# Loading and squaring of the per-chunk `e` tiles in the CIN kernel, decoupled from the `xa` chunk buffers

A Trainium2 kernel in Tile, reviewed for correctness before it was run.

## The reference

~~~python
import numpy as np
import jax
import jax.numpy as jnp
def _softmax(x, axis=-1):
    return jax.nn.softmax(x, axis=axis)
def _gelu(x):
    return jax.nn.gelu(x, approximate=True)
def _silu(x):
    return jax.nn.silu(x)
def _sigmoid(x):
    return jax.nn.sigmoid(x)
def _layernorm(x, axis=-1, eps=1e-5):
    m = jnp.mean(x, axis=axis, keepdims=True)
    v = jnp.var(x, axis=axis, keepdims=True)
    return (x - m) / jnp.sqrt(v + eps)
def _scatter_add(tgt, idx, src, axis=0):
    return tgt.at[idx].add(src)
def _segment_sum(src, seg, n):
    return jax.ops.segment_sum(src, seg, n)
kernel_name = 'mk_rec_standalone_d1_rec_5a0562'
def setup_inputs(seed: int = 0):
    np.random.seed(seed)
    _w = jnp.asarray
    def _rec_inputs():
        import jax
        import jax.numpy as jnp
        _rk = jax.random.key(seed)
        r_x = -0.000520686 + 1.00062 * jax.random.normal(jax.random.fold_in(_rk, 1), (1024, 64, 16), jnp.float32)
        return r_x
    r_x = _rec_inputs()
    def _L0_rec_setup():
        import jax, jax.numpy as jnp
        import numpy as np
        B, F, E = (2048, 64, 16)
        CROSS = [128, 128, 128]
        def _cin_forward(x, Ws, bs, fc_w, fc_b, split_half=True):
            x0 = x
            h = x
            xs = []
            n = len(Ws)
            for i in range(n):
                z = jnp.einsum('bfe,bge->bfge', x0, h)
                Bn, f0, fh, e = z.shape
                z = z.reshape(Bn, f0 * fh, e)
                y = jnp.einsum('oc,bce->boe', Ws[i], z) + bs[i][None, :, None]
                if split_half and i != n - 1:
                    half = y.shape[1] // 2
                    x_i, h = (y[:, :half, :], y[:, half:, :])
                else:
                    x_i, h = (y, y)
                xs.append(x_i)
            pooled = jnp.sum(jnp.concatenate(xs, axis=1), axis=2)
            return pooled @ fc_w.T + fc_b
        key = jax.random.key(seed)
        ks = jax.random.split(key, 16)
        x = jax.random.normal(ks[0], (B, F, E), dtype=jnp.float32)
        prev = F
        ws, bs = ([], [])
        fc_in = 0
        for i, out_ch in enumerate(CROSS):
            in_ch = F * prev
            s = 1.0 / np.sqrt(in_ch)
            ws.append(jax.random.uniform(ks[1 + 2 * i], (out_ch, in_ch), jnp.float32, -s, s))
            bs.append(jax.random.uniform(ks[2 + 2 * i], (out_ch,), jnp.float32, -s, s))
            if i != len(CROSS) - 1:
                out_ch //= 2
            prev = out_ch
            fc_in += prev
        sfc = 1.0 / np.sqrt(fc_in)
        fc_w = jax.random.uniform(ks[10], (1, fc_in), jnp.float32, -sfc, sfc)
        fc_b = jax.random.uniform(ks[11], (1,), jnp.float32, -sfc, sfc)
        return {'x': x, 'W0': ws[0], 'b0': bs[0], 'W1': ws[1], 'b1': bs[1], 'W2': ws[2], 'b2': bs[2], 'fc_w': fc_w, 'fc_b': fc_b}
    _L0_rec_all = _L0_rec_setup()
    _L0_rec_in = {k: v for k, v in _L0_rec_all.items() if k in ('W0', 'b0', 'W1', 'b1', 'W2', 'b2', 'fc_w', 'fc_b', )}
    del _L0_rec_all
    return {
        "r_x": r_x,
        "L0_rec_W0": _L0_rec_in["W0"],
        "L0_rec_b0": _L0_rec_in["b0"],
        "L0_rec_W1": _L0_rec_in["W1"],
        "L0_rec_b1": _L0_rec_in["b1"],
        "L0_rec_W2": _L0_rec_in["W2"],
        "L0_rec_b2": _L0_rec_in["b2"],
        "L0_rec_fc_w": _L0_rec_in["fc_w"],
        "L0_rec_fc_b": _L0_rec_in["fc_b"],
    }
def reference(r_x, L0_rec_W0, L0_rec_b0, L0_rec_W1, L0_rec_b1, L0_rec_W2, L0_rec_b2, L0_rec_fc_w, L0_rec_fc_b):
    import jax
    import jax.numpy as jnp
    def _L0_rec_ref(x, W0, b0, W1, b1, W2, b2, fc_w, fc_b):
        import jax, jax.numpy as jnp
        import numpy as np
        B, F, E = (2048, 64, 16)
        CROSS = [128, 128, 128]
        def _cin_forward(x, Ws, bs, fc_w, fc_b, split_half=True):
            x0 = x
            h = x
            xs = []
            n = len(Ws)
            for i in range(n):
                z = jnp.einsum('bfe,bge->bfge', x0, h)
                Bn, f0, fh, e = z.shape
                z = z.reshape(Bn, f0 * fh, e)
                y = jnp.einsum('oc,bce->boe', Ws[i], z) + bs[i][None, :, None]
                if split_half and i != n - 1:
                    half = y.shape[1] // 2
                    x_i, h = (y[:, :half, :], y[:, half:, :])
                else:
                    x_i, h = (y, y)
                xs.append(x_i)
            pooled = jnp.sum(jnp.concatenate(xs, axis=1), axis=2)
            return pooled @ fc_w.T + fc_b
        return _cin_forward(x, [W0, W1, W2], [b0, b1, b2], fc_w, fc_b)
    y = _L0_rec_ref(r_x, L0_rec_W0, L0_rec_b0, L0_rec_W1, L0_rec_b1, L0_rec_W2, L0_rec_b2, L0_rec_fc_w, L0_rec_fc_b)
    return y
~~~

## The kernel before

This version deadlocked:

~~~text
DeadlockException: Deadlock detected!
Tile xa_6_623 (needed by I-624, InstDMACopy from kernel.py::90) is waiting for a slot of tag 'xa' of pool 'xp' (bufs=3); all of that tag's slots are held by xa_2_503, xa_3_547, xa_7_595.
If the tiles on a line above must be live at the same time, raise bufs= for their tag or give some of them another tag.
  line 812, in kernel: with tile.TileContext(nc) as tc:
~~~

~~~python
from contextlib import ExitStack
import concourse.bass as bass
import concourse.tile as tile
from concourse import mybir
from concourse._compat import with_exitstack
F32 = mybir.dt.float32
AF = mybir.ActivationFunctionType
ALU = mybir.AluOpType
AX = mybir.AxisListType
F = 64
E = 16
B = 1024
CB = 32
N = CB * E
H2 = N // 2
CUT = 24
NCH = B // CB
NI = 4
NJ = 4
NT = NI * NJ
XR = 128 + NI
EXT = 96
HEAD = [2, 3, 0, 1]
NF = len(HEAD)
KEPT = HEAD[-2:]
NV = 200
SQ = slice(96, 128)
QS = 16.0
NZ = 14
SPAN = 31
NPAIR = NCH // 2 - 4
GROUPS = [(j, i) for j in range(2) for i in range(NI) if (j, i) != (1, 0)]
@with_exitstack
def cin_kernel(ctx, tc, xra, xrb, wh, w0r, w1h, w2t, wx1, wx0, vec, out):
    nc = tc.nc
    ctx.enter_context(tc.manual_schedule())
    const = ctx.enter_context(tc.tile_pool(name="const", bufs=1))
    xp = ctx.enter_context(tc.tile_pool(name="xp", bufs=3))
    sp = ctx.enter_context(tc.tile_pool(name="sp", bufs=2))
    ps = ctx.enter_context(tc.tile_pool(name="ps", bufs=2, space=bass.MemoryType.PSUM))
    dr = ctx.enter_context(tc.tile_pool(name="dr", bufs=1, space=bass.MemoryType.DRAM))
    halves = [slice(0, F), slice(F, 128)]
    def const_tile(name, shape):
        return const.tile(shape, F32, tag=name, name=name)
    blocks = [const_tile(f"z{n}", [128, NI, N]) for n in range(NZ)]
    vacant, left = list(range(NZ)), {}
    def take(uses=1):
        n = vacant.pop(0)
        left[n] = uses
        return n
    def used(n, times=1):
        left[n] -= times
        assert left[n] >= 0
        if left[n] == 0:
            vacant.append(n)
    def flat(n):
        return blocks[n].rearrange("p i n -> p (i n)")
    vs = const_tile("vs", [128, NV])
    nc.scalar.dma_start(out=vs, in_=vec)
    fc2, bh1, bh2 = vs[:, 0:1], vs[:, 1:2], vs[0:64, 2:3]
    bcol, fcol, fcb = vs[:, 3:5], vs[:, 5:7], vs[:, 7:8]
    w0ds, fcr = vs[:, 8:72], vs[:, 72:200]
    fv2 = const_tile("fv2", [128, 32])
    nc.scalar.activation(fv2, fc2.to_broadcast([128, 32]), AF.Identity, scale=QS)
    misc = ps.tile([128, N], F32, tag="acc", name="misc", bufs=4)
    zeros = nc.const_aps.tensor(0.0, [128, 128])
    for n in (128,) * 6 + (64,):
        nc.tensor.matmul(misc[:, 0:n], zeros, zeros[:, 0:n], start=True, stop=True)
    shift = const_tile("shift", [128, 96])
    nc.gpsimd.memset(shift, 0.0)
    for base in (0, 64, -64):
        nc.gpsimd.affine_select(
            out=shift, in_=shift, compare_op=ALU.not_equal, fill=1.0, base=base,
            pattern=[[-1, 96]], channel_multiplier=1,
        )
    ones = const_tile("ones", [128, 2])
    nc.gpsimd.memset(ones, 0.0)
    nc.gpsimd.memset(ones[0:64, 0:1], 1.0)
    nc.gpsimd.memset(ones[64:128, 1:2], 1.0)
    w_all = const_tile("w_all", [128, NT, 128])
    ws = const_tile("ws", [128, 5, 2 * NI, F])
    va, vb, v0 = (const_tile(n, [128, F]) for n in ("va", "vb", "v0"))
    res = const_tile("res", [128, 128])
    snaps = [const_tile(f"snap{n}", [128, N]) for n in range(4)]
    uu = const_tile("uu", [128, 2, N])
    xas, xbs, xxs, es = {}, {}, {}, {}
    def load_xa(c, at=slice(0, NI)):
        if c not in xas or at.start == 0:
            xas[c] = xp.tile([128, NI, N], F32, tag="xa", name=f"xa_{c}")
        nc.sync.dma_start(
            out=xas[c][:, at, :],
            in_=bass.AP(
                tensor=xra.tensor, offset=c * XR * N + at.start * N,
                ap=[[N, 128], [1, (at.stop - at.start) * N]],
            ),
        )
    def quarter(c, j):
        xbs.setdefault(c, {})[j] = xp.tile([128, N], F32, tag="xb", name=f"xb_{c}_{j}", bufs=9)
        return xbs[c][j]
    def load_xb(c, *js):
        for j in js or range(NJ):
            nc.sync.dma_start(out=quarter(c, j), in_=xrb[c, :, j, :])
    def load_e(c):
        es[c] = sp.tile([128, N], F32, tag="e", name=f"e_{c}", bufs=4)
        nc.sync.dma_start(out=es[c][halves[0]], in_=xra[c, 0:F])
    def load_xx(k):
        xxs[k] = sp.tile([128, N], F32, tag="xx", name=f"xx_{k}")
        for n in range(2):
            nc.sync.dma_start(out=xxs[k][halves[n]], in_=xra[2 * k + n, 0:F])
    def square(c):
        nc.scalar.activation(es[c][halves[1]], xas[c][halves[1], 0, :], AF.Square)
    def load_chunk(c):
        load_xa(c)
        load_xb(c)
    c0, c1, c2, c3 = HEAD
    w0b = take()
    w0t = blocks[w0b]
    w2b = [take(), take()]
    w2s = [flat(n) for n in w2b]
    w1b = take()
    w1s = flat(w1b)
    load_xa(c0, slice(0, 1))
    nc.sync.dma_start(out=w0t[:, 0, :], in_=wh)
    load_xa(c0, slice(1, 2))
    load_xa(c0, slice(2, 4))
    load_xa(c1, slice(0, 1))
    nc.sync.dma_start(out=w0t[:, 1:NJ, :], in_=w0r)
    load_xa(c1, slice(1, 4))
    w0s = [w0t[:, j, :].rearrange("p (i v g) -> p i v g", v=2, g=F) for j in range(NJ)]
    xb_gps = [quarter("gps", n) for n in range(2)]
    for k in range(2):
        nc.sync.dma_start(out=w2s[k], in_=w2t[k])
    nc.sync.dma_start(out=w1s, in_=w1h)
    load_xa(c2)
    load_xb(c2)
    def shifted(c, j, tag):
        xbs.setdefault(c, {})[j] = ps.tile(
            [128, N], F32, tag=tag, name=f"xp_{c}_{j}", bufs=4 if tag == "acc" else 2
        )
    def shift_pair(c, js):
        for r, j in enumerate(js):
            for h in range(2):
                at = 4 * (j + 1) + 16 * h
                nc.tensor.matmul(
                    xbs[c][j][halves[h]], shift[halves[r], at : at + F],
                    xas[c][halves[r], 0, :], start=True, stop=True,
                )
    for j, tag in enumerate(("y", "y", "set", "acc")):
        shifted(c0, j, tag)
    shift_pair(c0, (0, 1))
    shift_pair(c0, (2, 3))
    acc = const_tile("acc", [128, 2, NCH // 2, CB])
    hb = const_tile("hb", [128, NF // 2, N])
    accs, zs, ys, parts = {}, {}, {}, {}
    def new_acc(c, n=N, tag="acc"):
        if c == NCH - 1:
            parts[c] = [
                (ps.tile([128, cols.stop - cols.start], F32, tag=tag, name=f"acc_{c}_{n}", bufs=bufs), cols)
                for n, (tag, bufs, cols) in enumerate(
                    (("acc", 4, slice(0, E * CUT)), ("set", 2, slice(E * CUT, N)))
                )
            ]
            return
        accs[c] = ps.tile([128, n], F32, tag=tag, name=f"acc_{c}", bufs=4 if tag == "acc" else 2)
    def product(c, j, first=0, last=NI, engine=nc.vector, uses=1):
        if first == 0:
            zs[c, j] = take(uses)
        at = slice(first, last)
        engine.tensor_tensor(
            blocks[zs[c, j]][:, at, :], xas[c][:, at, :],
            xbs[c][j].unsqueeze(1).to_broadcast([128, last - first, N]), ALU.mult,
        )
    def pieces(c):
        return parts[c] if c in parts else [(accs[c], slice(0, N))]
    def half_contract(c, *js, last=None):
        for j in js:
            for i in range(NI):
                t = j * NI + i
                for n in range(2):
                    nc.tensor.matmul(
                        accs[c][halves[n]], w_all[:, t, 0:64],
                        blocks[zs[c, j]][:, i, n * H2 : (n + 1) * H2],
                        start=(t == 0), stop=(j == last and i == NI - 1),
                    )
            used(zs[c, j])
    def keep_h1(c):
        for n in range(2):
            nc.scalar.activation(
                hb[halves[c % 2], c // 2, n * H2 : (n + 1) * H2], accs[c][halves[n]],
                AF.Identity, bias=bh1[halves[n]],
            )
    def head_q_tile(k, j, i):
        t = j * NI + i
        for c in (2 * k, 2 * k + 1):
            nc.tensor.matmul(
                accs[c][halves[1 - c % 2]], w_all[:, t, 64:128], blocks[zs[c, j]][:, i, :],
                start=(t == 0), stop=False, skip_group_check=True,
            )
            used(zs[c, j])
    def factors(c, snap=3, which=slice(0, 1)):
        h = halves[c % 2]
        for acc_c, cols in pieces(c)[which]:
            q = snaps[snap][h, cols]
            nc.scalar.activation(
                q, acc_c[64 - h.start : 128 - h.start], AF.Identity, scale=1.0 / QS
            )
            if c in HEAD:
                hc = hb[h, c // 2, :]
                nc.vector.tensor_tensor(hc, acc_c[h], hc, ALU.add)
                nc.vector.tensor_tensor(uu[h, 0, :], hc, q, ALU.mult)
                continue
            nc.vector.scalar_tensor_tensor(
                uu[h, 0, cols], acc_c[h], bh1[h], q, ALU.add, ALU.mult
            )
    def x_v0x(k):
        nc.vector.scalar_tensor_tensor(uu[:, 1, :], ys[k], cx, xxs[k], ALU.add, ALU.mult)
    def sums(k, rows=slice(0, 128), of=slice(0, 2), half=slice(0, CB)):
        nc.vector.tensor_reduce(
            acc[rows, of, k, half],
            uu[rows, of, E * half.start : E * half.stop].rearrange("p k (b e) -> p k b e", e=E),
            AX.X,
            ALU.add,
        )
    def h1_weights(j, other=None):
        nc.vector.tensor_tensor(
            w_all[:, j * NI : (j + 1) * NI, 0:64], w0s[j][:, :, 0, :],
            w0s[j][:, :, 1, :] if other is None else other, ALU.add,
        )
    new_acc(c0, H2)
    w0p = ps.tile([128, 2, NI, F], F32, tag="set", name="w0p")
    w0q = misc.rearrange("p (j i g) -> p j i g", i=NI, g=F)
    w0o = [w0p[:, 0], w0p[:, 1], w0q[:, 0], w0q[:, 1]]
    nc.scalar.copy(w0o[0], w0s[0][:, :, 1, :])
    h1_weights(0, w0o[0])
    nc.scalar.copy(xb_gps[0], xbs[c0][1])
    xbs[c0][1] = xb_gps[0]
    for i in ((0, 2), (2, 3), (3, 4)):
        product(c0, 1, *i, engine=nc.gpsimd)
    product(c0, 0, 0, 1)
    product(c0, 0, 1, 2)
    product(c0, 0, 2, NI)
    nc.scalar.copy(w0o[1], w0s[1][:, :, 1, :])
    product(c0, 2, 0, 2)
    h1_weights(1, w0o[1])
    product(c0, 2, 2, NI)
    for j in (2, 3):
        nc.scalar.copy(w0o[j], w0s[j][:, :, 1, :])
    for j in (2, 3):
        h1_weights(j, w0o[j])
    used(w0b)
    half_contract(c0, 0)
    for j, tag in ((0, "y"), (3, "acc"), (1, "y"), (2, "set")):
        shifted(c1, j, tag)
    shift_pair(c1, (0, 3))
    half_contract(c0, 1)
    shift_pair(c1, (1, 2))
    new_acc(c1, H2)
    nc.scalar.copy(xb_gps[1], xbs[c1][3])
    xbs[c1][3] = xb_gps[1]
    product(c0, 3)
    load_chunk(c3)
    half_contract(c0, 2, 3, last=3)
    keep_h1(c0)
    for j in range(NJ - 1):
        product(c1, j)
    product(c1, NJ - 1, engine=nc.gpsimd)
    v2b = take()
    v2r = flat(v2b)[:, 0:1024].rearrange("p (n c) -> p n c", n=2)
    v2t = res[:, 0:F]
    for n in range(2):
        pv = ps.tile([128, 512], F32, tag=("set", "y")[n], name=f"pv2_{n}")
        for k in range(4):
            nc.tensor.matmul(
                pv[32 * k : 32 * k + 32], fv2, w2s[n][:, k * 512 : (k + 1) * 512],
                start=True, stop=True,
                tile_position=(0, 32 * k),
            )
        nc.vector.transpose(v2r[:, n, :], pv)
        used(w2b[n])
    v2q = v2r.rearrange("p n (s r) -> p (n s) r", r=32)[:, :, 0]
    for h in range(2):
        at = slice(32 * h, 32 * h + 32)
        nc.vector.tensor_copy(v2t[halves[h], at], v2q[halves[h]])
        nc.scalar.copy(v2t[halves[1 - h], at], v2q[halves[h]])
    used(v2b)
    half_contract(c1, 0, 3, 1)
    mb = take()
    m_sb = blocks[mb]
    pms = [
        ps.tile([128, N], F32, tag=tag, name=f"pm_{m}", bufs=4 if tag == "acc" else 2)
        for m, tag in enumerate(("acc", "set", "y", "y"))
    ]
    for m in (0, 1):
        for n in range(2):
            for h in range(2):
                nc.tensor.matmul(
                    pms[m + 2 * n][halves[h ^ n]], v2t[halves[h]],
                    w1s[halves[h], (m + 2 * n) * N : (m + 2 * n + 1) * N], start=True, stop=True,
                )
    used(w1b)
    cx = const_tile("cx", [128, 1])
    pcx = ps.tile([128, 1], F32, tag="acc", name="pcx", bufs=4)
    for to in halves:
        nc.tensor.matmul(pcx[to], v2t[0:64], bh2, start=True, stop=True)
    xb2 = ps.tile([128, N], F32, tag="set", name=f"xp_{c2}_{NJ - 1}")
    nc.scalar.copy(xb2, xbs[c2][NJ - 1])
    xbs[c2][NJ - 1] = xb2
    for m in (0, 2, 1, 3):
        nc.scalar.copy(m_sb[:, m, :], pms[m])
    half_contract(c1, 2, last=2)
    md = dr.tile([EXT, EXT, F], F32, tag="md", name="md")
    row = EXT * F
    def m_ap(f1, f2, dims):
        return bass.AP(tensor=md.tensor, offset=md.offset + f1 * row + f2 * F, ap=dims)
    m_rows = m_sb.rearrange("p m c -> p (m c)")
    for half, queue in enumerate((nc.sync, nc.scalar)):
        queue.dma_start(
            out=m_ap(0, 32 * half, [[row, F], [1, 32 * F]]), in_=m_rows[halves[half]]
        )
    nc.sync.dma_start(out=m_ap(64, 32, [[row, 32], [1, 32 * F]]), in_=m_rows[64:96])
    nc.sync.dma_start(out=m_ap(32, 64, [[row, 32], [1, 32 * F]]), in_=m_rows[32:64])
    nc.sync.dma_start(out=m_ap(64, 64, [[row, 32], [1, 4 * F]]), in_=m_rows[0:32, 0 : 4 * F])
    nc.sync.dma_start(
        out=m_ap(64, 68, [[row, 4], [4 * F, 7], [1, 4 * F]]),
        in_=m_rows[0:4, 4 * F :].rearrange("p (k c) -> p k c", c=4 * F),
    )
    used(mb)
    for j in (0, 1):
        xb3 = ps.tile([128, N], F32, tag="y", name=f"xp_{c3}_{j}")
        nc.scalar.copy(xb3, xbs[c3][j])
        xbs[c3][j] = xb3
    nc.scalar.activation(cx, pcx, AF.Identity, scale=1.0 / QS)
    keep_h1(c1)
    new_acc(c2, H2)
    for j in range(NJ):
        product(c2, j, uses=1 + NI)
    product(c3, NJ - 1, engine=nc.gpsimd, uses=1 + NI)
    nc.gpsimd.tensor_tensor(
        ws[:, 0], w_all[:, 8:16, 0:64], w_all[:, 0:8, 0:64], ALU.subtract
    )
    half_contract(c2, *range(NJ), last=3)
    msb = take()
    ms = flat(msb).rearrange("p (v t g) -> p v t g", v=2, g=F)
    def skewed(f1, f2, dims):
        at = len(dims) - 2
        return m_ap(f1, f2, dims[:at] + [[row + F, F]] + dims[at:])
    queues = (nc.sync, nc.scalar)
    def read_columns(j, queue, half):
        queue.dma_start(
            out=ms[halves[half], 1, j * NI : (j + 1) * NI],
            in_=skewed(0, 16 * half + 4 * (j + 1), [[row, NI], [1, F]]),
        )
    def read_rows(js, queue, half):
        queue.dma_start(
            out=ms[halves[half], 0].rearrange("p (j i) g -> p j (i g)", i=NI)[:, js],
            in_=skewed(
                16 * half + 4 * (js.start + 1), 0, [[4 * row, js.stop - js.start], [1, NI * F]]
            ),
        )
    for half, queue in enumerate(queues):
        read_rows(slice(0, 1), queue, half)
        read_columns(0, queue, half)
        read_rows(slice(1, NJ), queue, half)
    new_acc(c3, H2)
    for j in range(NJ - 1):
        product(c3, j, uses=1 + NI)
    keep_h1(c2)
    half_contract(c3, 0, 3, 1, 2, last=2)
    for j in range(1, NJ):
        for half in range(2):
            read_columns(j, nc.scalar if half and j == 2 else nc.sync, half)
    nc.sync.dma_start(out=va[halves[1]], in_=m_ap(0, 0, [[row + F, F], [1, F]]))
    def q_weights(j):
        at = slice(j * NI, (j + 1) * NI)
        nc.vector.tensor_tensor(w_all[:, at, 64:128], ms[:, 0, at], ms[:, 1, at], ALU.add)
    keep_h1(c3)
    for j in range(NJ):
        q_weights(j)
    used(msb)
    nc.vector.memset(w_all[SQ, (NJ - 1) * NI, 64:128], 0.0)
    load_chunk(4)
    for n in (0, 1):
        load_e(n)
        square(n)
    for c in KEPT:
        new_acc(c, tag="set")
    for t in range(NT):
        head_q_tile(0, t // NI, t % NI)
    nc.gpsimd.tensor_tensor(ws[:, 2], w_all[:, 0:8, 0:64], w_all[:, 0:8, 64:128], ALU.subtract)
    nc.gpsimd.tensor_tensor(ws[:, 1], ws[:, 0], w_all[:, 0:8, 64:128], ALU.add)
    nc.gpsimd.tensor_tensor(ws[:, 3], w_all[:, 8:16, 64:128], ws[:, 1], ALU.subtract)
    nc.gpsimd.tensor_tensor(vb[halves[1]], va[halves[1]], w0ds[halves[1]], ALU.subtract)
    nc.scalar.activation(ws[:, 4], w_all[:, 8:16, 0:64], AF.Identity, scale=-1.0)
    nc.scalar.activation(ws[:, 4, NI], ws[:, 2, NI], AF.Identity, scale=-1.0)
    cst = const_tile("cst", [128, 1])
    csl = const_tile("csl", [128, 1])
    nc.gpsimd.memset(acc[64:128, 0, NCH // 2 - 1, CUT:], 0.0)
    ops = []
    def at(when, fn, *args, **flags):
        ops.append((when, len(ops), fn, args, flags))
    def zipped(when, *columns):
        for n, column in enumerate(columns):
            for m, (fn, *args) in enumerate(column):
                at(when + m + n / len(columns), fn, *args)
    def mm(out, w, rhs, start=False, stop=False):
        nc.tensor.matmul(out, w, rhs, start=start, stop=stop, skip_group_check=True)
    wxs = {}
    def load_wx(v, wx):
        wxs[v] = take()
        nc.sync.dma_start(out=flat(wxs[v]), in_=wx)
    def weigh(v, fc):
        w = flat(wxs[v]).rearrange("p (k c) -> p k c", c=F)
        nc.gpsimd.tensor_tensor(w, w, fc.unsqueeze(1).to_broadcast([128, 32, F]), ALU.mult)
    def add_up(v):
        w = flat(wxs[v]).rearrange("p (k c) -> p k c", c=F)
        nc.vector.tensor_reduce(shift[:, 32 * v : 32 * v + 32], w, AX.X, ALU.add)
        used(wxs[v])
    def place(v, out, scale):
        for m in range(2):
            nc.scalar.activation(
                out[halves[0], 32 * m : 32 * m + 32],
                shift[halves[m], 32 * v : 32 * v + 32], AF.Identity, scale=scale,
            )
    def second(c, j):
        bank = ps.tile([128, N], F32, tag="y", name=f"xp_{c}_{j}")
        nc.scalar.copy(bank, xbs[c][j])
        xbs[c][j] = bank
    def plain_product(when, c, j):
        at(when - 2.6, second, c, j)
        at(when, product, c, j, uses=NI)
    def q_extra(c, w, out=None, start=False):
        for acc_c, cols in [(out, slice(0, N))] if out is not None else pieces(c):
            mm(acc_c[halves[1 - c % 2]], w, es[c][:, cols], start=start)
    def h_extra(c, out=None, start=False):
        for acc_c, cols in [(out, slice(0, N))] if out is not None else pieces(c):
            mm(acc_c[halves[c % 2]], w0ds[halves[1]], es[c][halves[1], cols], start=start)
    def v0x(c, tag):
        if c // 2 not in ys:
            ys[c // 2] = ps.tile(
                [128, N], F32, tag=tag, name=f"y_{c // 2}", bufs=4 if tag == "acc" else 2
            )
        mm(ys[c // 2][halves[c % 2]], v0[halves[0]], es[c][halves[0]], start=True, stop=True)
    def extras(k, tag, start_q=False, start_h=False):
        return [
            [
                (q_extra, 2 * k + 1 - n, va, None, start_q),
                (h_extra, 2 * k + n, None, start_h),
                (v0x, 2 * k + n, tag),
            ]
            for n in range(2)
        ]
    def contract(c, j, i, piece=0, start=False):
        acc_c, cols = pieces(c)[piece]
        t, z = j * NI + i, blocks[zs[c, j]][:, i, cols]
        start = start and t == 0
        if c % 2 == 0:
            mm(acc_c, w_all[:, t], z, start=start)
        else:
            for n in range(2):
                mm(acc_c[halves[n]], w_all[:, t, 64 * (1 - n) : 64 * (2 - n)], z, start=start)
        if piece == len(pieces(c)) - 1:
            used(zs[c, j])
    def contract_all(when, c, piece=0, start=False):
        for t in range(NT):
            at(when + t, contract, c, t // NI, t % NI, piece, start)
    def w_bank(p, name, tag, bufs):
        if name not in p:
            p[name] = ps.tile([128, N], F32, tag=tag, name=f"{name}_{p['k']}", bufs=bufs)
        return p[name]
    def alpha(p):
        return w_bank(p, "alpha", "acc", 4)[p["A"]]
    def delta(p):
        return w_bank(p, "delta", "acc", 4)[p["O"]]
    def beta(p):
        return w_bank(p, "beta", "set", 2)[p["O"]]
    def w_job(p, out, w, t, name, start=False):
        j, i = t // NI % 2, t % NI
        b = p[name][j]
        mm(out(p), w[:, t], blocks[b][:, i, :], start=start)
        used(b)
    def w_run(p, out, w, name, start=False, at_t=0):
        return [
            (w_job, p, out, w, j * NI + i + at_t, name, start and n == 0)
            for n, (j, i) in enumerate(GROUPS)
        ]
    wh_all, wq_all = w_all[:, :, 0:64], w_all[:, :, 64:128]
    s1, s2, s3, s4, neg = (ws[:, n] for n in range(5))
    def w_product(p, c, j, name, uses):
        p.setdefault(name, {})[j % 2] = b = take(uses)
        nc.vector.tensor_tensor(
            blocks[b], xas[c], xbs[c][j].unsqueeze(1).to_broadcast([128, NI, N]), ALU.mult
        )
    def w_both(p, j):
        bank = xbs[p["b"]][j + 2]
        nc.vector.tensor_tensor(bank, bank, xbs[p["b"]][j], ALU.add)
        xbs[p["b"]][j] = bank
    def w_mix(p, j, out, in0, in1):
        if out not in p:
            p[out] = {}
        if j not in p[out]:
            p[out][j] = take(9 if j == 0 else 7)
        o, x, y = p[out][j], p[in0][j], p[in1][j]
        tiles = slice(j, NI)
        nc.gpsimd.tensor_tensor(
            blocks[o][:, tiles], blocks[x][:, tiles], blocks[y][:, tiles], ALU.subtract
        )
        for b in (x, y):
            if b != o:
                used(b)
    def snap_p1(p):
        nc.scalar.copy(snaps[0][p["O"]], alpha(p))
    def snap_u2(p):
        nc.scalar.activation(snaps[1][p["O"]], alpha(p), AF.Identity, bias=bh1[p["A"]])
    def snap_p7(p):
        nc.scalar.copy(snaps[2][p["A"]], delta(p))
    def w_hb(p):
        hb_ = snaps[2][p["A"]]
        nc.vector.scalar_tensor_tensor(hb_, alpha(p), bh1[p["A"]], hb_, ALU.add, ALU.add)
    def w_qa(p):
        q = snaps[0][p["O"]]
        nc.vector.tensor_tensor(q, beta(p), q, ALU.add)
    def w_ha(p):
        nc.vector.tensor_tensor(delta(p), delta(p), snaps[1][p["O"]], ALU.add)
    def w_uu(p, x, out, factor):
        nc.vector.scalar_tensor_tensor(
            uu[p[out], 0], x(p), 1.0 / QS, factor[p[out]], ALU.mult, ALU.mult
        )
    def load_pair(t, p):
        a, b = p["a"], p["b"]
        at(t - 34, load_xa, b)
        at(t - 33.5, load_xb, b, 2, 0)
        at(t - 28, load_xa, a)
        at(t - 27.9, load_xb, a, 0)
        at(t - 27.8, load_xb, b, 3, 1)
        at(t - 27.7, load_xb, a, 1, 2, 3)
        for c in (b, a):
            at(t - 26, load_e, c)
        at(t - 25.9, load_xx, p["k"])
    def make_pair(t, p):
        a, b = p["a"], p["b"]
        for when, c, j, name, uses in (
            (-21.4, b, 2, "B22", 5), (-15.8, a, 0, "X", 5), (-12.2, b, 3, "B22", 6),
            (-2, a, 1, "X", 6), (1.6, a, 2, "B21", 5), (4.2, a, 3, "B21", 6),
        ):
            at(t + when - 2.7, second, c, j)
            at(t + when, w_product, p, c, j, name, uses)
        for j, (d, t3) in enumerate(((-18.7, -18.4), (-9.5, -6.1))):
            at(t + d, w_both, p, j)
            at(t + t3, w_product, p, b, j, "T3", 9)
        for when, j, *names in (
            (-7, 0, "T2", "T3", "X"), (0.7, 1, "T2", "T3", "X"),
            (4.7, 0, "T3", "B22", "T2"), (10, 1, "T3", "B22", "T2"),
            (14, 0, "T2", "T2", "B21"), (19.3, 1, "T2", "T2", "B21"),
        ):
            at(t + when, w_mix, p, j, *names)
        at(t - 3.5, square, b)
        at(t - 3, square, a)
    def first_fill(p):
        a = p["a"]
        return [
            (w_job, p, beta, wq_all, NI, "X"), (w_job, p, delta, wh_all, NI, "X"),
            (w_job, p, beta, wq_all, NT - NI, "B21"),
            (lambda: q_extra(a, va, p["beta"]),),
        ]
    def second_fill(p):
        a = p["a"]
        return [
            (w_job, p, delta, wh_all, NT - NI, "B21"),
            (lambda: h_extra(a, p["delta"]),), (v0x, a, "set"),
        ]
    def late_run(p):
        b = p["b"]
        return [
            (w_job, p, alpha, neg, NI, "T3"), (w_job, p, alpha, s4, NI, "B22"),
        ] + w_run(p, alpha, s4, "B22") + [(lambda: q_extra(b, vb, p["alpha"]),)]
    def window(t, p, fill, late):
        b = p["b"]
        zipped(
            t,
            w_run(p, alpha, wq_all, "X", True) + fill[0] + w_run(p, alpha, s2, "T2")
            + fill[1] + w_run(p, alpha, s1, "T3")
            + [
                (w_job, p, alpha, wh_all, NI, "T3"), (w_job, p, alpha, s1, NI, "B22"),
                (lambda: h_extra(b, p["alpha"]),), (v0x, b, "set"),
            ],
            w_run(p, delta, s3, "T3", True) + late
            + w_run(p, beta, wq_all, "B21", True, 2 * NI) + w_run(p, delta, neg, "T2"),
        )
        at(t + 6.8, snap_p1, p)
        at(t + 6.9, snap_p7, p)
        at(t + 6.8 + len(fill[0]) + 7, snap_u2, p)
    def end_pair(t, p, whens):
        hb_, qa, uub, ha, uua, xv, add = whens
        at(t + hb_, w_hb, p)
        at(t + qa, w_qa, p)
        at(t + uub, w_uu, p, alpha, "A", snaps[2])
        at(t + ha, w_ha, p)
        at(t + uua, w_uu, p, delta, "O", snaps[0])
        at(t + xv, x_v0x, p["k"])
        at(t + add, sums, p["k"])
    at(-6, load_chunk, 5)
    for n in (4, 5):
        at(-5.5, load_e, n)
    at(-4, load_wx, 1, wx1)
    at(8, weigh, 1, fcr[:, 64:128])
    at(17.4, add_up, 1)
    at(17.5, place, 1, va, QS)
    at(17.6, place, 1, vb, QS)
    at(-3, load_xa, 2)
    at(-2, load_wx, 0, wx0)
    at(15, weigh, 0, fcr[:, 0:64])
    at(22.9, add_up, 0)
    at(23, place, 0, v0, 1.0)
    at(-1.9, load_xx, 0)
    at(-1.8, load_xx, 2)
    at(-1.5, square, 4)
    at(2, square, 5)
    for j in range(NJ):
        plain_product(-5 + 3 * j, 4, j)
    for j in range(NJ - 1):
        plain_product(7 + 2.6 * j, 5, j)
    at(2, product, 5, NJ - 1, engine=nc.gpsimd, uses=NI)
    at(4, load_xb, 2)
    at(9, load_xa, 3)
    at(9.8, load_xb, 3)
    for j in range(NJ - 1):
        plain_product(14.8 + 2.6 * j, 2, j)
    at(11, product, 2, NJ - 1, engine=nc.gpsimd, uses=NI)
    for j in range(2):
        plain_product(24 + 2.6 * j, 3, j)
    for j in range(2, NJ):
        at(17 + 5 * (j - 2), product, 3, j, engine=nc.gpsimd, uses=NI)
    for c in (4, 5):
        at(-0.5, new_acc, c)
        contract_all(16 * (c - 4), c, start=True)
    zipped(32, *extras(2, "y"))
    for n in (2, 3):
        at(34.9, load_e, n)
        at(36, square, n)
        at(34.95, new_acc, n)
    for t in range(NT):
        at(35 + t, head_q_tile, 1, t // NI, t % NI)
    at(37, x_v0x, 2)
    at(37.5, factors, 4)
    at(38, factors, 5)
    at(39, sums, 2)
    T0 = 52
    pairs = []
    for n in range(NPAIR):
        k = n + 3
        s = k % 2
        p = {"k": k, "A": halves[s], "O": halves[1 - s], "b": 2 * k + s, "a": 2 * k + 1 - s}
        pairs.append(p)
        t = T0 + SPAN * n
        load_pair(t, p)
        make_pair(t, p)
        if n == 0:
            lists = extras(0, "y", start_h=True), extras(1, "y", start_h=True)
            window(t, p, (lists[0][1], lists[1][1]), lists[0][0] + lists[1][0])
            for m, f in enumerate((0, 1)):
                u = t + 11 + 10 * m
                at(u + 0.1, x_v0x, m)
                for c in (2 * m, 2 * m + 1):
                    at(u + 0.2, factors, c)
                at(u + 0.3, sums, m)
                if m == 0:
                    at(u + 0.4, load_xx, 1)
        else:
            q = pairs[-2]
            window(t, p, (first_fill(q), second_fill(q)), late_run(q))
            end_pair(t, q, (0.7, 11.7, 17.9, 22.3, 23.2, 24, 27.5))
    NP = NCH // 2
    QP = NP // 4
    res = res.rearrange("p (k b) -> p k b", b=CB)
    outs = out.rearrange("(k h b) o -> h k (b o)", h=2, b=CB)
    po = []
    def pool(k0, k1, part=0, **flags):
        g, at = k0 // QP, slice(k0 % QP, (k1 - 1) % QP + 1)
        nc.tensor.matmul(
            po[0][32 * g : 32 * g + 2, at, :], ones, acc[:, part, k0:k1, :],
            tile_position=(0, 32 * g), skip_group_check=True, **flags,
        )
    def finish(k0, k1, queue):
        g, at = k0 // QP, slice(k0 % QP, (k1 - 1) % QP + 1)
        rows = slice(32 * g, 32 * g + 2)
        nc.scalar.activation(
            res[rows, at, :], po[0][rows, at, :], AF.Identity, bias=cst[rows]
        )
        queue.dma_start(out=outs[:, k0:k1, :], in_=res[rows, at, :])
    def constant():
        pc = ps.tile([128, 1], F32, tag="y", name="pc")
        for j in range(2):
            nc.tensor.matmul(
                pc, fcol[:, j : j + 1].to_broadcast([128, 128]), bcol[:, j : j + 1],
                start=(j == 0), stop=(j == 1),
            )
        nc.scalar.activation(cst, pc, AF.Identity, bias=fcb, scale=float(E))
        nc.scalar.activation(csl, cst, AF.Identity, scale=1.0 / (128 * E))
    at(15.5, constant)
    c, k = NCH - 1, NP - 1
    t, q = T0 + SPAN * NPAIR, pairs[-1]
    for n in (c - 1, c):
        at(t - 31, load_xa, n)
        at(t - 30.5, load_xb, n)
        at(t - 30, load_e, n)
        at(t - 3, square, n)
        for j in range(NJ):
            plain_product(t - 22.8 + 3.3 * (j + 4 * (n % 2)), n, j)
    at(t - 0.1, new_acc, c - 1)
    at(t + 11.9, new_acc, c)
    at(t - 30, load_xx, k)
    lists = extras(k, "y", True, True)
    zipped(
        t, first_fill(q) + second_fill(q)[:1] + lists[1][:1] + second_fill(q)[1:], late_run(q)
    )
    end_pair(t, q, (0.7, 4, 11, 8, 9, 9.5, 13))
    t += 12
    zipped(t, lists[0], lists[1][1:])
    t += 3
    contract_all(t, c - 1)
    contract_all(t + NT, c)
    first, last = slice(0, CUT), slice(E * CUT, N)
    at(t + 4, x_v0x, k)
    def before_last():
        factors(c - 1, 3)
        sums(k, of=slice(1, 2))
        sums(k, slice(0, 64), slice(0, 1))
        done = acc[:, :, 0:k, :]
        nc.vector.tensor_tensor(done[:, 0], done[:, 0], done[:, 1], ALU.add)
        po.append(ps.tile([128, QP, CB], F32, tag="set", name="po"))
    def pools():
        quarters = [(n, min(n + QP, k)) for n in range(0, NP, QP)]
        for m in quarters:
            pool(*m, start=True, stop=True)
        pool(k, NP, 1, start=True, stop=False)
        for m in quarters:
            finish(*m, nc.sync)
    at(t + NT - 0.5, before_last)
    at(t + NT + 7.5, pools)
    at(t + 2 * NT - 0.4, factors, c, 3)
    at(t + 2 * NT - 0.3, sums, k, slice(64, 128), slice(0, 1), first)
    contract_all(t + 2 * NT, c, 1)
    for when, n, fn, args, flags in sorted(ops, key=lambda op: op[:2]):
        fn(*args, **flags)
    factors(c, 3, slice(1, 2))
    pool(NP - 1, NP, start=False, stop=True)
    pl = ps.tile([1, N - E * CUT], F32, tag="acc", name="pl", bufs=4)
    nc.tensor.matmul(pl, ones[:, 1:2], uu[:, 1, last], start=True, stop=False)
    nc.tensor.matmul(
        pl, csl, nc.const_aps.tensor(1.0, [128, N - E * CUT]), start=False, stop=False
    )
    nc.tensor.matmul(pl, ones[:, 1:2], uu[:, 0, last], start=False, stop=True)
    rows, (even, odd) = slice(96, 98), (outs[0:1, NP - 1], outs[1:2, NP - 1])
    nc.scalar.activation(
        res[rows, QP - 1], po[0][rows, QP - 1], AF.Identity, bias=cst[rows]
    )
    nc.sync.dma_start(out=even, in_=res[96:97, QP - 1])
    nc.sync.dma_start(out=odd[:, first], in_=res[97:98, QP - 1, first])
    rl = hb[0:1, 0, 0 : CB - CUT]
    nc.vector.tensor_reduce(rl, pl.rearrange("p (b e) -> p b e", e=E), AX.X, ALU.add)
    nc.sync.dma_start(out=odd[:, CUT:], in_=rl)
def kernel(r_x, L0_rec_W0, L0_rec_b0, L0_rec_W1, L0_rec_b1, L0_rec_W2, L0_rec_b2, L0_rec_fc_w, L0_rec_fc_b):
    import numpy as np
    import concourse.bacc as bacc
    from concourse.bass_utils import run_bass_kernel_spmd as run
    p = np.arange(128)[:, None]
    t = np.arange(NT)[None, :]
    f = (p % F + t % NI) % F
    g = (p % F + 16 * (p // F) + 4 * (t // NI + 1)) % F
    x = np.asarray(r_x).reshape(NCH, CB, F, E).transpose(0, 2, 1, 3).reshape(NCH, F, N)
    xra = x[:, np.arange(XR) % F]
    xrb = x[:, g[:, ::NI]]
    w0 = np.asarray(L0_rec_W0).reshape(128, F, F)
    w1 = np.asarray(L0_rec_W1).reshape(128, F, F)
    w2 = np.asarray(L0_rec_W2).reshape(128, F, F)
    w0p = np.stack([w0[64:, f, g], w0[64:, g, f]]).transpose(2, 3, 0, 1)
    d = np.arange(F)
    w0p[SQ, NT - NI] = 0
    w0p = w0p.reshape(128, NJ, N)
    w1q = w1[64:].reshape(64, 2, 2, 16 * F)
    w1q = np.stack([w1q[:, :, 0], w1q[:, ::-1, 1]], axis=2).transpose(1, 0, 2, 3).reshape(128, 32 * F)
    b0, b1, b2 = (np.asarray(b) for b in (L0_rec_b0, L0_rec_b1, L0_rec_b2))
    fc = np.asarray(L0_rec_fc_w)[0]
    vec = np.concatenate([
        np.stack([
            fc[128:], np.tile(b0[64:], 2), np.tile(b1[64:], 2), np.concatenate([b0[:64], b1[:64]]),
            b2, fc[:128], fc[128:], np.full(128, np.asarray(L0_rec_fc_b)[0]),
        ], axis=1),
        np.tile(w0[64:, d, d].T, (2, 1)),
        np.tile(fc[:128], (128, 1)),
    ], axis=1)
    def summed(w):
        return w.reshape(w.shape[0], F, 2, 32).transpose(2, 1, 3, 0).reshape(128, -1)
    ins = {
        "xra": xra,
        "xrb": xrb,
        "wh": w0p[:, 0],
        "w0r": w0p[:, 1:],
        "w1h": w1q,
        "w2t": w2.reshape(128, 2, 2, 16, 2, 32).transpose(2, 0, 1, 4, 3, 5).reshape(2, 128, 32 * F),
        "wx1": summed(w1[:64]),
        "wx0": summed(w0[:64]),
        "vec": vec,
    }
    nc = bacc.Bacc("TRN2", target_bir_lowering=False, num_devices=1)
    arrays, args = {}, []
    for name, a in ins.items():
        a = np.ascontiguousarray(a)
        arrays[f"in_{name}"] = a
        args.append(nc.dram_tensor(f"in_{name}", a.shape, mybir.dt.from_np(a.dtype), kind="ExternalInput").ap())
    o = nc.dram_tensor("out_0", (B, 1), F32, kind="ExternalOutput").ap()
    with tile.TileContext(nc) as tc:
        cin_kernel(tc, *args, o)
    r = run(nc, [arrays], core_ids=[0])
    return r.results[0]["out_0"]
~~~

## The change

The square of each chunk used to read the `xa` tile, which kept the slots of chunks 2 and 3 occupied long after their products were done. `load_e` now fetches rows 0 to 127 of `xra`, which hold the chunk twice, and `square` squares the upper half of the `e` tile in place. The three `xa` slots can therefore turn over as soon as the products finish. The `e` tiles of chunks 4, 5, 0 and 1 are loaded together ahead of the timed list, and their squares run at step 26, shortly before the first extras need them.

~~~diff
--- before.py
+++ after.py
@@ -101,15 +101,15 @@
         for j in js or range(NJ):
             nc.sync.dma_start(out=quarter(c, j), in_=xrb[c, :, j, :])
     def load_e(c):
         es[c] = sp.tile([128, N], F32, tag="e", name=f"e_{c}", bufs=4)
-        nc.sync.dma_start(out=es[c][halves[0]], in_=xra[c, 0:F])
+        nc.sync.dma_start(out=es[c], in_=xra[c, 0:128])
     def load_xx(k):
         xxs[k] = sp.tile([128, N], F32, tag="xx", name=f"xx_{k}")
         for n in range(2):
             nc.sync.dma_start(out=xxs[k][halves[n]], in_=xra[2 * k + n, 0:F])
     def square(c):
-        nc.scalar.activation(es[c][halves[1]], xas[c][halves[1], 0, :], AF.Square)
+        nc.scalar.activation(es[c][halves[1]], es[c][halves[1]], AF.Square)
     def load_chunk(c):
         load_xa(c)
         load_xb(c)
     c0, c1, c2, c3 = HEAD
@@ -378,11 +378,10 @@
         q_weights(j)
     used(msb)
     nc.vector.memset(w_all[SQ, (NJ - 1) * NI, 64:128], 0.0)
     load_chunk(4)
-    for n in (0, 1):
+    for n in (4, 5, 0, 1):
         load_e(n)
-        square(n)
     for c in KEPT:
         new_acc(c, tag="set")
     for t in range(NT):
         head_q_tile(0, t // NI, t % NI)
@@ -598,10 +597,8 @@
         at(t + uua, w_uu, p, delta, "O", snaps[0])
         at(t + xv, x_v0x, p["k"])
         at(t + add, sums, p["k"])
     at(-6, load_chunk, 5)
-    for n in (4, 5):
-        at(-5.5, load_e, n)
     at(-4, load_wx, 1, wx1)
     at(8, weigh, 1, fcr[:, 64:128])
     at(17.4, add_up, 1)
     at(17.5, place, 1, va, QS)
@@ -612,10 +609,10 @@
     at(22.9, add_up, 0)
     at(23, place, 0, v0, 1.0)
     at(-1.9, load_xx, 0)
     at(-1.8, load_xx, 2)
-    at(-1.5, square, 4)
-    at(2, square, 5)
+    for n in (4, 5, 0, 1):
+        at(26, square, n)
     for j in range(NJ):
         plain_product(-5 + 3 * j, 4, j)
     for j in range(NJ - 1):
         plain_product(7 + 2.6 * j, 5, j)
~~~

## The check

The check is the build for the chip, then a run in the instruction-level simulator with its race detector on. The run must end, and the outputs must be finite and agree with the reference within bounds. The ways it can end:

A. it passes
B. a data race: two accesses to the same memory (SBUF, PSUM or DRAM) that nothing orders, a PSUM bank conflict among them
C. a semaphore race: a wait that different increments can meet, or an increment or clear that is not ordered with a wait and can change what the wait sees
D. deadlock or hang: instructions wait on each other for ever, whether the build finds the cycle, the simulator stops, or the run times out
E. NaN or inf turns up in an output or on the way
F. wrong values: finite, but they differ from the reference by more than the check allows
G. a read of memory that was never written or still holds another tile's data, or an access out of bounds
H. the build refuses the kernel: no space, an operand or instruction that the hardware rules do not allow, or a check of the builder such as low-precision accumulation
I. the chip stops the program with an error

## The review, before the run

**Data and layout: safe.** `xra = x[:, np.arange(XR) % F]` has 132 rows, so `xra[c, 0:128]` is in bounds and rows 64–127 repeat the chunk. `es[c]` is `[128, N]` and the shapes match. The in-place `AF.Square` reads and writes the same bytes in one instruction. It follows the DMA through the tile dependency. `q_extra` and `h_extra` read `es[c][halves[1]]` after it, and `v0x` reads the untouched lower half. The squares of 4 and 5 at 26 precede `zipped(32, *extras(2, "y"))`. Numerics are unchanged.

**`xa`, 3 slots: the reported deadlock is gone.** The last readers are now products.
- xa_2: last product at 20.
- xa_3: 26.6.
- xa_7: 45.9 (`T3`).
- xa_6: 56.2.

The loads are xa_7 at 18, xa_6 at 24, xa_8 at 49 and xa_9 at 55. xa_6 takes xa_2's slot, which is free after 20. Later pairs repeat with period 31, and the tail loads of chunks 30 and 31 at 393 also fit.

**`e`, 4 slots: the doubtful place.** First writes on the sync queue, in code order, are 4, 5, 0, 1 (before the list), then 7, 6 at `t - 26` = 26, then 2, 3 at 34.9.
- e_4, e_5, e_0 and e_1 fill all four slots.
- e_7 and e_6 wait for e_4 and e_5, whose last readers are `extras(2)` at about 32–34 on the PE. Nothing there needs a sync DMA issued after 26, so this wait resolves.
- e_2 at 34.9 now finds e_0, e_1, e_7 and e_6 live.
- e_0 and e_1 are read by `extras(0)`, which runs inside `window` of the first pair at T0 = 52. These are positions 7–9 of the two zipped columns, steps 59 to 61.5.
- e_7 and e_6 live longer, into the next window at 83.
- So e_2 cannot be written before the PE passes about step 61.

**Who waits for e_2.** `at(36, square, n)` puts the square of chunk 2 on ScalarE. Under `tc.manual_schedule()` each engine should follow the code order, so ScalarE stops at step 36. The Trainium skill's PSUM page describes the ScalarE queue as strict FIFO.

Behind that square on ScalarE stand:
- the activations of `factors(4)` and `factors(5)` at 37.5 and 38;
- `second(7, 3)` at 37.1;
- `second(6, 1)` at 47.3.

**Can the PE reach step 61 without them? No, for two separate reasons.**
- `alpha` first writes an `acc` bank at 52. That tag has 4 slots, held by acc_4, acc_5, acc_2 and acc_3. acc_4 and acc_5 are freed only by `factors`.
- `w_run(p, alpha, wq_all, "X", True)` reaches `X[1]` at 56. That block comes from `w_product(p, a, 1, "X")` at 50, which reads the bank that `second(6, 1)` fills.

The cycle is: load of e_2 → slot of e_0 or e_1 → `extras(0)` on the PE → `factors` and `second` on ScalarE → `square(2)` → load of e_2. The edit left the count of `e` tiles, the 34.9 loads and the squares at 36 as they were. The earlier stop at xa_6, step 24, came before this point in the sync queue and could hide it.

If allocation followed one global program order, the build would stop sooner, at e_7 on step 26. Only a scheduler free to move the later ScalarE work ahead of `square(2)` would escape. The earlier message named a single waiting `xa` tile and no `e` tile, which suggests that the sync queue is kept in order.

**Other checks.** `y` banks: the holders around 27–47 overlap two at a time, and the waits resolve on VectorE. `set` banks: acc_0 and acc_1 hold both until `factors` at 63, and `beta` is first written by window list two after the late items. Uninitialised reads: the whole `e` tile is written by its DMA. Races: Tile generates the semaphores, and nothing manual was added.

Least trust: `load_e` of chunks 2 and 3 at 34.9 with `bufs=4`, together with `square` at 36.

Chances: A 10%, B 2%, C 1%, D 82%, E 1%, F 2%, G 1%, H 1%, I 0%.

Forecast: D

## The result

The version deadlocked.

~~~text
DeadlockException: Deadlock detected!
Tile e_2_673 (needed by I-674, InstDMACopy from kernel.py::105) is waiting for a slot of tag 'e' of pool 'sp' (bufs=4); all of that tag's slots are held by e_0_438, e_1_440, e_6_643, e_7_641.
Tile alpha_3_739 (needed by I-740, InstMatmult from kernel.py::405) is waiting for a slot of tag 'acc' of pool 'ps' (bufs=4); all of that tag's slots are held by acc_2_677, acc_3_678, acc_4_513, acc_5_514.
If the tiles on a line above must be live at the same time, raise bufs= for their tag or give some of them another tag.
  line 809, in kernel: with tile.TileContext(nc) as tc:
~~~

## The repair

A later version passed the same check. Against the failing version:

~~~diff
--- before.py
+++ after.py
@@ -428,8 +428,9 @@
         at(when - 2.6, second, c, j)
         at(when, product, c, j, uses=NI)
     def q_extra(c, w, out=None, start=False):
+        half = halves[c % 2 if out is not None else 1 - c % 2]
         for acc_c, cols in [(out, slice(0, N))] if out is not None else pieces(c):
-            mm(acc_c[halves[1 - c % 2]], w, es[c][:, cols], start=start)
+            mm(acc_c[half], w, es[c][:, cols], start=start)
     def h_extra(c, out=None, start=False):
         for acc_c, cols in [(out, slice(0, N))] if out is not None else pieces(c):
             mm(acc_c[halves[c % 2]], w0ds[halves[1]], es[c][halves[1], cols], start=start)
@@ -533,8 +534,8 @@
         at(t - 27.8, load_xb, b, 3, 1)
         at(t - 27.7, load_xb, a, 1, 2, 3)
         for c in (b, a):
-            at(t - 26, load_e, c)
-        at(t - 25.9, load_xx, p["k"])
+            at(t + 12, load_e, c)
+        at(t + 12.2, load_xx, p["k"])
     def make_pair(t, p):
         a, b = p["a"], p["b"]
         for when, c, j, name, uses in (
@@ -549,11 +550,11 @@
         for when, j, *names in (
             (-7, 0, "T2", "T3", "X"), (0.7, 1, "T2", "T3", "X"),
             (4.7, 0, "T3", "B22", "T2"), (10, 1, "T3", "B22", "T2"),
-            (14, 0, "T2", "T2", "B21"), (19.3, 1, "T2", "T2", "B21"),
+            (15.2, 0, "T2", "T2", "B21"), (20.5, 1, "T2", "T2", "B21"),
         ):
             at(t + when, w_mix, p, j, *names)
-        at(t - 3.5, square, b)
-        at(t - 3, square, a)
+        at(t + 19.5, square, b)
+        at(t + 19.6, square, a)
     def first_fill(p):
         a = p["a"]
         return [
@@ -699,19 +700,18 @@
     for n in (c - 1, c):
         at(t - 31, load_xa, n)
         at(t - 30.5, load_xb, n)
-        at(t - 30, load_e, n)
+        at(t - 11, load_e, n)
         at(t - 3, square, n)
         for j in range(NJ):
             plain_product(t - 22.8 + 3.3 * (j + 4 * (n % 2)), n, j)
     at(t - 0.1, new_acc, c - 1)
     at(t + 11.9, new_acc, c)
-    at(t - 30, load_xx, k)
+    at(t - 6, load_xx, k)
     lists = extras(k, "y", True, True)
-    zipped(
-        t, first_fill(q) + second_fill(q)[:1] + lists[1][:1] + second_fill(q)[1:], late_run(q)
-    )
-    end_pair(t, q, (0.7, 4, 11, 8, 9, 9.5, 13))
-    t += 12
+    zipped(t, first_fill(q) + second_fill(q)[:1] + lists[1][:1] + second_fill(q)[1:])
+    zipped(t + 2.5, late_run(q))
+    end_pair(t, q, (0.7, 4.5, 12.8, 8.5, 9, 9.5, 13.5))
+    t += 13
     zipped(t, lists[0], lists[1][1:])
     t += 3
     contract_all(t, c - 1)
~~~

## Which parts matter

Each of these was run through the same check:

- the repair without its part at lines 702 to 702 (from `at(t - 30, load_e, n)`) of the failing version: passed the check
- the repair without its part at lines 431 to 432 (from `for acc_c, cols in [(out, slice(0, N))] if out is not None else pieces`) of the failing version: read memory that it had not written, or went out of bounds ("RuntimeError: Attempt to read data for psum tensor beta_3_809 (id: 57) accessed memory that's potentially conflicting with /   - acc_0_442 (line 164, id: 25)")
- the repair without its part at lines 708 to 714 (from `at(t - 30, load_xx, k)`) of the failing version: gave wrong values ("output 0 (1024, 1): relative error 6.525e-02 (under 2e-2 is asked for); farthest at (896, 0): 0.9369162321090698 for 0.07642936706542969")
- only the part of the repair at lines 431 to 432 (from `for acc_c, cols in [(out, slice(0, N))] if out is not None else pieces`) of the failing version: deadlocked, as before
- only the part of the repair at lines 552 to 556 (from `(14, 0, "T2", "T2", "B21"), (19.3, 1, "T2", "T2", "B21"),`) of the failing version: deadlocked, as before
- only the part of the repair at lines 702 to 702 (from `at(t - 30, load_e, n)`) of the failing version: deadlocked, as before

## Why

**Fault.** The four `e` slots are claimed in an order that the later steps cannot release. The lines are `at(t - 26, load_e, c)` in `load_pair`, with `at(34.9, load_e, n)` and `at(36, square, n)` for chunks 2 and 3, under `bufs=4`.

Code order, with T0 = 52 and first pair k = 3 (b = 7, a = 6):
- Before the list, `e` is loaded for 4, 5, 0 and 1.
- Step 26: `e_7` and `e_6` take the slots of `e_4` and `e_5`, whose last readers are `extras(2)` at 32 to 34.5.
- Step 34.9: `e_2` is loaded. The holders are `e_0`, `e_1`, `e_6` and `e_7`, as the tool prints.
- Step 36: `square(2)` on ScalarE needs `e_2`.
- Steps 37.5 and 38: `factors(4)` and `factors(5)` start with a ScalarE activation. They are the last readers of `acc_4` and `acc_5`.
- Step 52: the first `alpha` matmul needs a fifth `acc` bank. The holders are `acc_2`, `acc_3`, `acc_4` and `acc_5`.
- Steps 59 to 61.5: `extras(0)` makes the last reads of `e_0` and `e_1`. `e_6` and `e_7` are read later still.

The waits close in a ring. The load of `e_2` waits for `extras(0)`, which stands on the PE behind `alpha`. `alpha` waits for `factors`, which stands on ScalarE behind `square(2)`, and that waits for `e_2`. The two lines of the message are the two slot waits in this ring.

The edit did not create the ring: the earlier version loaded 7 and 6 at 26 and 2 and 3 at 34.9 as well. Its sync queue stopped first at `xa_6`, step 24. The edit removed the need for `xa_2` at step 36, which uncovered the next stop.

**What cures it.** `at(t + 12, load_e, c)` moves `e_7` and `e_6` to step 64. `e_2` and `e_3` then take the slots of `e_4` and `e_5`, and `e_7` and `e_6` take those of `e_0` and `e_1`, free after 61.5. This cures the order and does not merely quiet the check. The squares must move with the loads (to `t + 19.5` and `t + 19.6`), because `square` looks up `es[c]`, which `load_e` sets.

The `load_pair` part was neither run alone nor left out. Its role is inferred: each listed repair that keeps it got past the deadlock, while lines 431–432, 552–556 and 702 alone did not.

`at(t + 12.2, load_xx, ...)` appears needed too (not run). With `xx_4` at 57.1 ahead of `xx_1` at 63.4 and two slots, `xx_1` would wait for `x_v0x(3)` at 107, while `x_v0x(1)` at 73.1 needs it first.

**Separate faults behind the deadlock**, on lines the failing version also has:
- `q_extra` with `out` writes `halves[1 - c % 2]`, but its callers keep their result in `halves[c % 2]` (for k = 3, a = 6, `beta` uses `p["O"]` = `halves[0]`). Its matmul has `start=False`, so it accumulates onto a half that this `beta` tile never began. Without this part the check stops on `beta_3_809` against `acc_0_442`.
- In the tail, `late_run(q)` was zipped from t + 0.5, ahead of `w_hb` at t + 0.7, so `alpha` was changed before `w_hb` read it. The repair starts it at `t + 2.5`. Without this part values are wrong, farthest at row 896. That row is the first of chunk 28, which is `b` of the last pair (k = 14). The link is read from the code.

**Not needed:** line 702; the repair passes without it. **Not settled:** whether the move of `w_mix` from 14 and 19.3 to 15.2 and 20.5 matters.

## On a chip

The build raises the exception, so no program reaches a chip. Queues that kept this order with four `e` slots would hang, since the Trainium skill's page on debugging hangs gives an unsatisfiable set of waits as a cause. The `q_extra` fault would give silent wrong sums instead: the half that `beta(p)` reads lacks the `va` term. By its PSUM page, the matmul without `first_mm` adds onto stale data in the other half where the written bit is set.

## The review in hindsight

The forecast was right and the two slot waits of its ring are the ones the tool printed. The deciding step was counting `e` slots in code order up to "e_2 at 34.9 now finds e_0, e_1, e_7 and e_6 live". Noting that "acc_4 and acc_5 are freed only by `factors`" then closed it; both holder lists match the message. The second route, through `X[1]` at 56, was never reached.

Two real flaws did not change the letter. The review says that "`q_extra` and `h_extra` read `es[c][halves[1]]`", but `q_extra` reads `es[c][:, cols]`, the whole tile. It looked only at what `q_extra` reads, not at where it writes. Comparing `acc_c[halves[1 - c % 2]]` with `beta(p)`, which is `[p["O"]]`, for a = 6 would have shown the wrong half.

The tail was passed after its `xa` loads alone. Setting `late_run(q)` from t + 0.5 beside `w_hb` at t + 0.7 would have shown the second hidden fault.

## What to carry to other kernels

When an edit clears one slot deadlock, recount every other tag in first-write order against each holder's last read, because the first stop can hide later ones. Follow each waiting load to the engine queue behind its consumer, and ask whether the holders' last readers need anything from that queue. When one helper serves several destinations, check which half it writes at each call: here a wrong half and a misordered tail both lay behind the deadlock.
